# A change to a kernel

A Trainium2 kernel in Tile for eight cores. Each change is traced through the code before it is run; then its result is given, and at the end why.

## The inputs

From the reference program:

~~~python
kernel_name = 'mk_seq_preln_d2_jaxref_r8_ad51bc'
~~~

The reference program's inputs, by name, type and shape, before any split over the cores:

~~~text
L0_attn_x: bfloat16 [2, 1024, 128]
L0_attn_ln_gamma: bfloat16 [128]
L0_attn_ln_beta: bfloat16 [128]
L0_attn_w_qkv: bfloat16 [128, 3072]
L0_attn_w_out: bfloat16 [1024, 128]
L0_ffn_switch_w: bfloat16 [128, 8]
L0_ffn_switch_b: bfloat16 [8]
L0_ffn_w1: bfloat16 [8, 128, 512]
L0_ffn_b1: bfloat16 [8, 512]
L0_ffn_w2: bfloat16 [8, 512, 128]
L0_ffn_b2: bfloat16 [8, 128]
L1_attn_Wq: bfloat16 [128, 128]
L1_attn_bq: bfloat16 [128]
L1_attn_Wk: bfloat16 [128, 128]
L1_attn_bk: bfloat16 [128]
L1_attn_Wv: bfloat16 [128, 128]
L1_attn_bv: bfloat16 [128]
L1_attn_Wo: bfloat16 [128, 128]
L1_attn_bo: bfloat16 [128]
L1_ffn_W_r: bfloat16 [128, 128]
L1_ffn_W_k: bfloat16 [128, 128]
L1_ffn_W_v: bfloat16 [128, 128]
L1_ffn_mu_r: bfloat16 [128]
L1_ffn_mu_k: bfloat16 [128]
~~~

## The kernel

This version passes the check below. Parts that the changes do not touch are left out, as marked.

~~~python
import itertools
import numpy as np
import ml_dtypes
from concourse import mybir, bass
from concourse.libnrt import get_dma_mask_from_physical, logical_to_physical_core_id
ACT = mybir.ActivationFunctionType
ALU = mybir.AluOpType
BF = mybir.dt.bfloat16
F32 = mybir.dt.float32
AX = mybir.AxisListType
POOL = mybir.EngineType.Pool
GROUPS = [list(range(8))]
HALVES = [[0, 1, 2, 3], [4, 5, 6, 7]]
EPS = 1e-5
def input_shard_spec():
    return {"L0_attn_x": ("core_a", None, None)}
def _bf(a):
    return np.ascontiguousarray(a, dtype=np.float32).astype(ml_dtypes.bfloat16)
def _rope_tables():
    inv = 1.0 / 10000.0 ** (np.arange(0, 64, 2, dtype=np.float32) / 64.0)
    pos = np.maximum(np.arange(1024, dtype=np.float32) - 1.0, 0.0)
    ang = inv[:, None] * pos[None, :]
    c, s = np.cos(ang), np.sin(ang)
    cos = np.concatenate([c, c, c, c], 0)
    sin = np.concatenate([-s, s, -s, s], 0)
    return _bf(np.stack([cos, sin], 1))
def _core_consts():
    t = np.zeros((4, 128, 260), np.float32)
    for j in range(4):
        for s in range(4):
            blk = (j + s) % 4
            t[j, :, 32 * s:32 * s + 32] = 1.0 if blk <= j else 0.0
            t[j, :, 128 + 32 * s:128 + 32 * s + 32] = 1.0 if blk <= j - 1 else 0.0
        t[j, :, 256] = 1.0 if j == 3 else 0.0
        t[j, :, 257] = 0.0 if j == 3 else 1.0
        t[j, :, 258] = 0.0 if j == 0 else 1.0
    return _bf(t)
def _consts():
    c = np.zeros((128, 128 + 4 + 128 + 264 + 128), np.float32)
    c[:, 0:128] = np.eye(128)
    for p in range(128):
        c[p, 128 + (p % 32) // 8] = 1.0
    for a in range(4):
        c[:, 132 + 32 * a + 8 * a:132 + 32 * a + 8 * a + 8] = 1.0
    c[:, 260:260 + 231] = 1.0
    c[:, 524:652] = 1.0
    return _bf(c)
def _masks4(src, dsts):
    legal = [get_dma_mask_from_physical(src, d) for d in dsts]
    used, out = 0, [0] * len(dsts)
    for k in sorted(range(len(dsts)), key=lambda i: bin(legal[i]).count("1")):
        free = [e for e in range(16) if (legal[k] & ~used) >> e & 1][:4]
        assert len(free) == 4
        for e in free:
            out[k] |= 1 << e
            used |= 1 << e
    return out
CHUNKS = [(0, 4), (4, 4)]
def kernel(tc, ins, outs):
    nc = tc.nc
    out = outs[0]
    V, S, G, T = nc.vector, nc.scalar, nc.gpsimd, nc.tensor
    x = ins["L0_attn_x"]
    NCH = len(CHUNKS)
# ... lines 65 to 68 left out
    sb = tc.alloc_tile_pool(name="sb", bufs=1)
    wk = tc.alloc_tile_pool(name="wk", bufs=3)
    psS = tc.alloc_tile_pool(name="psS", bufs=2, space=bass.MemoryType.PSUM)
    psV = tc.alloc_tile_pool(name="psV", bufs=1, space=bass.MemoryType.PSUM)
    psM = tc.alloc_tile_pool(name="psM", bufs=2, space=bass.MemoryType.PSUM)
    def mk(shape, dt, name):
        return sb.tile(shape, dt, name=name)
    count = itertools.count()
    def tk(shape, dt, name):
        return sb.tile(shape, dt, name=f"{name}_{next(count)}")
    def misc(shape, dt=F32):
        return psM.tile(shape, dt, tag="m", name="m")
# ... lines 81 to 91 left out
    W = mk([128, 3, 256], BF, "W")
# ... lines 93 to 98 left out
    ident = cst[:, 0:128]
    amask = cst[:, 128:132]
    onesx = cst[:, 132:260]
    ones = cst[:, 524:652]
# ... lines 103 to 110 left out
    for c, (m0, nm) in enumerate(CHUNKS):
# ... lines 112 to 115 left out
    nc.sync.dma_start(out=ccst[:], in_=d_core[bass.ds(j, 1)].squeeze(0))
    idf = mk([128, 128], F32, "idf")
    nc.sync.dma_start(out=idf[:], in_=d_idf[:, :])
    WO = mk([128, 8, 128], BF, "WO")
    nc.sync.dma_start(out=WO[:], in_=ins["L0_attn_w_out"].rearrange("(k p) d -> p k d", p=128))
# ... lines 121 to 128 left out
    nc.sync.dma_start(out=B1[:], in_=ins["L0_ffn_b1"][:, :])
    B2 = mk([8, 128], BF, "B2")
    nc.sync.dma_start(out=B2[:], in_=ins["L0_ffn_b2"][:, :])
    W2 = mk([128, 8, 4, 128], BF, "W2")
    nc.sync.dma_start(
# ... lines 134 to 143 left out
    S.preload_act_table_set("exp_and_others")
    warm = mk([128, 512], BF, "warm")
    V.memset(warm[:], 0.0)
    def heat(n):
        d = psS.tile([128, 2, 512], F32, name="s")
        for _ in range(n):
            T.matmul(d[:, 0, :], warm[:, 0:128], warm[:], start=True, stop=True)
    heat(16)
    mhalf = mk([128, 8], F32, "mhalf")
    G.memset(mhalf[:], -0.5)
    VT = mk([128, 8, 4, 65], BF, "VT")
    G.memset(VT[:, :, :, 64:65], 1.0)
    VX = mk([128, 8, 4, 128], BF, "VX")
# ... lines 157 to 159 left out
    def swap():
        for s in range(2):
            for u in range(2):
                V.tensor_copy(Wsw[:, s, :, u, :], Wv5[:, s, :, 1 - u, :])
    gbf = mk([128, 2], F32, "gbf")
    S.copy(gbf[:], gb[:])
    xnT = mk([128, 1024], BF, "xnT")
    st = mk([128, 8, 6], F32, "st")
# ... lines 168 to 171 left out
    def ln0_stats(h):
        for g in range(2 * h, 2 * h + 2):
            for m in range(2 * g, 2 * g + 2):
                V.bn_stats(st[:, m, :], xa[:, m, :])
            for m in range(2 * g, 2 * g + 2):
                V.bn_aggr(mv[:, m, :], st[:, m, :])
            gs = slice(2 * g, 2 * g + 2)
            V.tensor_scalar(vv[:, gs], mv[:, gs, 1], 1.0 + EPS, EPS * EPS, ALU.mult, ALU.add)
            G.tensor_tensor(rs[:, gs], vv[:, gs], mhalf[:, 0:2], ALU.pow)
    xzs = {}
    def ln0_scale(h):
        for m in range(4 * h, 4 * h + 4):
            xz = xzs[m] = mk([128, 128], BF, f"xz{m}")
            V.tensor_scalar(xz[:], xa[:, m, :], mv[:, m, 0:1], rs[:, m:m + 1], ALU.subtract, ALU.mult)
    def ln0_out(h):
        for i in range(2):
            pt = misc([128, 2, 128], BF)
            for u in range(2):
                T.transpose(pt[:, u, :], xzs[4 * h + 2 * i + u][:], ident)
            pf = pt[:].rearrange("p a b -> p (a b)")
            o = slice(512 * h + 256 * i, 512 * h + 256 * i + 256)
            if i == 1 and h == 0:
                V.tensor_scalar(xnT[:, o], pf, gbf[:, 0:1], gbf[:, 1:2], ALU.mult, ALU.add)
            else:
                S.activation(xnT[:, o], pf, ACT.Identity, bias=gbf[:, 1:2], scale=gbf[:, 0:1])
    QT = [mk([128, 1024], BF, f"QT{p}") for p in range(2)]
    KT = [mk([128, 1024], BF, f"KT{p}") for p in range(2)]
    have = set()
    def qk_proj(s, p, h, dst):
# ... lines 201 to 204 left out
        t1 = wk.tile([128, 2, 512], BF, name="t1")
        a = psS.tile([128, 2, 512], F32, name="s")
        T.matmul(a[:, 0, :], wa, xnT[:, o], start=True, stop=True)
        T.matmul(a[:, 1, :], wb, xnT[:, o], start=True, stop=True)
        t0 = wk.tile([128, 2, 512], BF, name="t0")
# ... lines 210 to 213 left out
    def qk_late(s, p, h, dst, ns):
# ... lines 215 to 217 left out
        t1 = wk.tile([128, 2, 512], BF, name="t1")
        for i, w in enumerate((wa, wb)):
# ... lines 220 to 225 left out
            yield ns
    def v_proj(t2_, act=False):
        a = misc([128, 2, 256])
        for i in range(2):
            t = 2 * t2_ + i
            T.matmul(a[:, i, :], xnT[:, 128 * t:128 * t + 128], W[:, 2, :], start=True, stop=True)
        o = VT[:, 2 * t2_:2 * t2_ + 2, :, 0:64]
        i_ = a[:].rearrange("p t (h c) -> p t h c", h=4)
        if act:
            S.copy(o, i_)
        else:
            V.tensor_copy(o, i_)
    ln0_stats(0)
# ... lines 239 to 246 left out
    v_proj(0, act=True)
    def rest_proj():
        yield from qk_late(1, 0, 1, KT[0], 450)
        for i in range(1, 4):
            v_proj(i)
            yield 450
        for args in ((0, 1, 0, QT[1]), (1, 1, 0, KT[1]), (1, 1, 1, KT[1])):
            yield from qk_late(*args, 480)
        for args in ((0, 0, 1, QT[0]), (0, 1, 1, QT[1])):
            yield from qk_late(*args, 900)
    WT = mk([128, 7, 128], BF, "WT")
    colf = mk([128, 5], F32, "colf")
    swf = mk([128, 8], F32, "swf")
    onef = mk([1, 128], F32, "onef")
    rowf = mk([1, 136], F32, "rowf")
    iota = mk([128, 8], F32, "iota")
    amf = mk([128, 4], F32, "amf")
    ccf = mk([128, 3], F32, "ccf")
    def consts():
        V.tensor_copy(ccf[:], ccst[:, 256:259])
        V.tensor_copy(amf[:], amask)
        V.tensor_copy(swf[:], sw[:])
        G.memset(onef[:], 1.0)
        V.tensor_copy(rowf[:], rows[:])
        for e in range(8):
            G.memset(iota[:, e:e + 1], float(e))
        yield 600
        for g0, g1 in ((0, 4), (4, 7)):
            pw = misc([128, 4, 128], BF)
            for i in range(g0, g1):
                T.transpose(pw[:, i - g0, :], Wraw[:, i, :], ident)
            V.tensor_copy(WT[:, g0:g1, :], pw[:, 0:g1 - g0, :])
            yield 600
        V.tensor_copy(colf[:], cols[:])
        yield 600
    def group_send(srcs, dst, dst_of):
        with tc.collective(replica_groups=GROUPS, shared_outs=[dst], sems=1, alternate_barrier_sems=True) as cc:
            (r,) = cc.sems
            for arm in tc.SwitchCoreId([POOL], n=128):
                me = arm.logical % 8
                base = arm.logical - me
                g0 = me - me % 4
                phys = [logical_to_physical_core_id(base + g0 + k, node_id_4=arm.node_id_4) for k in range(4)]
                masks = _masks4(arm.pa.phys, phys)
                cc.remote_dma_fused([
                    bass.RemoteDMATransfer(
                        srcs=[bass.Src(srcs(k))],
                        dsts=[bass.Dst(dst_of(me % 4, k), rid=arm.pa.rid, pnc=phys[k] % 8, write_sem=r.sem)],
                        dma_engine_mask=masks[k],
                    )
                    for k in range(4)
                ])
            cc.wait_inc(r, 16, acquire=[dst])
    def layer_norm(xt, n, o):
        s6 = tk([128, 6], F32, name="s6")
        m2 = tk([128, 2], F32, name="m2")
        r1 = tk([128, 1], F32, name="r1")
        ve = tk([128, 1], F32, name="ve")
        V.bn_stats(s6[0:n, :], xt)
        V.bn_aggr(m2[0:n, :], s6[0:n, :])
        V.tensor_scalar(ve[0:n, :], m2[0:n, 1:2], EPS, None, ALU.add)
        G.tensor_tensor(r1[0:n, :], ve[0:n, :], mhalf[0:n, 0:1], ALU.pow)
        V.tensor_scalar(o, xt, m2[0:n, 0:1], r1[0:n, 0:1], ALU.subtract, ALU.mult)
    def ln_steps(xt, n, o, extra=None):
        s6 = tk([128, 6], F32, name="s6")
        m2 = tk([128, 2], F32, name="m2")
        r1 = tk([128, 1], F32, name="r1")
        ve = tk([128, 1], F32, name="ve")
        V.bn_stats(s6[0:n, :], xt)
        V.bn_aggr(m2[0:n, :], s6[0:n, :])
        V.tensor_scalar(ve[0:n, :], m2[0:n, 1:2], EPS, None, ALU.add)
        G.tensor_tensor(r1[0:n, :], ve[0:n, :], mhalf[0:n, 0:1], ALU.pow)
        if extra:
            extra()
        yield 1500
        V.tensor_scalar(o, xt, m2[0:n, 0:1], r1[0:n, 0:1], ALU.subtract, ALU.mult)
        yield 450
    RC = [[mk([128, 128 * nm], BF, f"R{c}{p}") for p in range(2)] for c, (m0, nm) in enumerate(CHUNKS)]
# ... lines 325 to 340 left out
    def attn_all():
        pvs = {}
        def scores(c, p, u):
# ... lines 344 to 346 left out
            s = psS.tile([128, 2, 512], F32, name="s")
# ... lines 348 to 355 left out
            pt = wk.tile([128, 2, per, nq], BF, name="pt")
            S.activation(pt[:].rearrange("p a i q -> p a (i q)"), s[:, :, 0:per * nq], ACT.Exp, scale=0.125)
            return pt
        def values(c, p, u, pt):
            m0, nm = CHUNKS[c]
            per = 4 // nm
            if u == 0:
                pvs[c, p] = [psV.tile([128, 4, 65], F32, name=f"pv{a}") for a in range(2)]
            pv = pvs[c, p]
            for i in range(per):
                t = per * u + i
                for a in range(2):
                    for m in range(nm):
                        T.matmul(
                            pv[a][:, m, :], pt[:, a, i, 128 * m:128 * m + 128], VT[:, t, 2 * p + a, :],
                            start=(t == 0 and m == 0), stop=(t == 7), skip_group_check=True,
                        )
            if u < 8 // per - 1:
                return
            cx = wk.tile([128, 4, 2, 64], BF, name="cx")
            for a in range(2):
                rc = wk.tile([128, 4], F32, name="rc")
                V.reciprocal(rc[:, 0:nm], pv[a][:, 0:nm, 64])
                V.tensor_mul(
                    cx[:, 0:nm, a, :], pv[a][:, 0:nm, 0:64], rc[:, 0:nm].unsqueeze(2).to_broadcast([128, nm, 64])
                )
            cf = cx[:].rearrange("p m a c -> p (m a c)")
            R = RC[c][p]
            group_send(lambda k: cf[32 * k:32 * k + 32, 0:128 * nm], R[:], lambda me, k: R[32 * me:32 * me + 32, :])
            sent.add((c, p))
        def ready(w):
            c, p, u = w
            m0, nm = CHUNKS[c]
            need = {(0, p, m0 // 4), (0, p, (m0 + nm - 1) // 4), (1, p, ((u + 1) * (4 // nm) - 1) // 4)}
            return need <= have
        work = [(c, p, u) for c in range(NCH) for p in range(2) for u in range(2 * CHUNKS[c][1])]
        yield from pipeline(work, scores, values, ready, 940)
    x2 = [mk([32 * nm, 128], F32, f"x2{c}") for c, (m0, nm) in enumerate(CHUNKS)]
    pay = [mk([128, 34 * nm], BF, f"pay{c}") for c, (m0, nm) in enumerate(CHUNKS)]
    HT = [mk([128, 4, 34 * nm], BF, f"HT{c}") for c, (m0, nm) in enumerate(CHUNKS)]
    halo_src = mk([128, 2, 9], BF, "halo_src")
    G.memset(halo_src[:, :, 0:1], 0.0)
    def tail(c, idle):
        m0, nm = CHUNKS[c]
        n = 32 * nm
        def evac(o, i, alt):
            if idle and alt:
                S.copy(o, i)
            else:
                V.tensor_copy(o, i)
        cts = []
        for p in range(2):
            while (c, p) not in sent:
                yield 100
            yield 3300
            pt = misc([128, 4, 128], BF)
            for m in range(nm):
                T.transpose(pt[:, m, :], RC[c][p][:, 128 * m:128 * m + 128], ident)
            ct = tk([128, 4, 4, 32], BF, name="ct")
            V.tensor_copy(
                ct[:, :, 0:nm, :].rearrange("p h m r -> p m h r"),
                pt[:, 0:nm, :].rearrange("p m (h r) -> p m h r", h=4),
            )
            cts.append(ct)
        yield 900
        po = misc([128, 128])
        for p in range(2):
            for hg in range(4):
                T.matmul(
                    po[0:n, :], cts[p][:, hg, 0:nm, :].rearrange("p m r -> p (m r)"), WO[:, 2 * hg + p, :],
                    start=(hg + p == 0), stop=(hg + p == 4), skip_group_check=True,
                )
        x1 = tk([128, 128], F32, name="x1")[0:n, :]
        V.tensor_add(x1, po[0:n, :], xo[c][:])
        yield 600
        tt = tk([128, 128], F32, name="tt")[0:n, :]
        yield from ln_steps(x1, n, tt)
        tb = tk([128, 128], BF, name="tb")[0:n, :]
        V.tensor_copy(tb, tt)
        ptf = misc([128, 128])
        T.transpose(ptf[:, 0:n], tt, idf[0:n, 0:n])
        tTf = tk([128, 128], F32, name="tTf")
        V.tensor_copy(tTf[:, 0:n], ptf[:, 0:n])
        yield 800
        pl = misc([128, 8])
        T.matmul(pl[0:n, :], tTf[:, 0:n], swf[:], start=True, stop=False)
        T.matmul(pl[0:n, :], onef[:, 0:n], rowf[:, 0:8], start=False, stop=True)
        lg = tk([128, 8], F32, name="lg")[0:n, :]
        V.tensor_copy(lg, pl[0:n, :])
        mx = tk([128, 8], F32, name="mx")[0:n, :]
        ix = tk([128, 8], mybir.dt.uint32, name="ix")[0:n, :]
        V.max_with_indices(mx, ix, lg)
        ixf = tk([128, 1], F32, name="ixf")[0:n, :]
        V.tensor_copy(ixf, ix[:, 0:1])
        mask = tk([128, 8], BF, name="mask")[0:n, :]
        V.tensor_scalar(mask, iota[0:n, :], ixf, None, ALU.is_equal)
        yield 1300
        dm = tk([128, 8, 128], BF, name="dm")
        te = tk([128, 8, 128], BF, name="te")
        for h in range(2):
            e0 = slice(4 * h, 4 * h + 4)
            V.tensor_mul(
                dm[0:n, e0, 0:n], ident[0:n, 0:n].unsqueeze(1).to_broadcast([n, 4, n]),
                mask[:, e0].unsqueeze(2).to_broadcast([n, 4, n]),
            )
        nm_ = tk([128, 1], F32, name="nm")[0:n, :]
        V.tensor_scalar(nm_, mx[:, 0:1], -1.0, None, ALU.mult)
        yield 900
        pes = []
        for h in range(2):
            e0 = slice(4 * h, 4 * h + 4)
            pe = misc([128, 4, 128])
            T.matmul(pe[:, :, 0:n], tb, dm[0:n, e0, 0:n], start=True, stop=True)
            evac(te[:, e0, 0:n], pe[:, :, 0:n], h == 0)
            yield 500
        ex = tk([128, 8], F32, name="ex")[0:n, :]
        den = tk([128, 1], F32, name="den")[0:n, :]
        S.activation(ex, lg, ACT.Exp, bias=nm_, accum_out=den)
        pm = misc([8, 128], BF)
        T.transpose(pm[:, 0:n], mask, ident[0:n, 0:n])
        mT = tk([8, 128], BF, name="mT")[:, 0:n]
        V.tensor_copy(mT, pm[:, 0:n])
        gate = tk([128, 1], F32, name="gate")[0:n, :]
        V.reciprocal(gate, den)
        gm = tk([128, 8], F32, name="gm")[0:n, :]
        V.tensor_scalar(gm, mask, gate, 0.5, ALU.mult, ALU.mult)
        yield 700
        gl = tk([128, 4, 128], BF, name="gl")
        xhs, ths = [], []
        for h in range(2):
            xh = tk([128, 2, 128], BF, name="xh")[:, :, 0:n]
            for fs in ((0, 1),) if idle else ((0,), (1,)):
                ph = misc([128, 2, 128])
                for f2 in fs:
                    f = 2 * h + f2
                    for e in range(8):
                        T.matmul(
                            ph[:, f2, 0:n], W1[:, e, 128 * f:128 * f + 128], te[:, e, 0:n], start=(e == 0), stop=False
                        )
                    T.matmul(ph[:, f2, 0:n], B1[:, 128 * f:128 * f + 128], mT, start=False, stop=True)
                fs_ = slice(fs[0], fs[-1] + 1)
                evac(xh[:, fs_], ph[:, fs_, 0:n], True)
                if fs == (0,):
                    yield 900
            sq = tk([128, 2, 128], BF, name="sq")[:, :, 0:n]
            V.tensor_mul(sq, xh, xh)
            V.tensor_scalar(sq, sq, 0.044715, 1.0, ALU.mult, ALU.add)
            V.tensor_mul(sq, sq, xh)
            yield 1500
            th = tk([128, 2, 128], BF, name="th")[:, :, 0:n]
            S.activation(th, sq, ACT.Tanh, scale=0.7978845608028654)
            xhs.append(xh)
            ths.append(th)
        pb = misc([128, 128])
        T.matmul(pb[0:n, :], mT, B2[:], start=True, stop=True)
        xc = x2[c][:]
        V.scalar_tensor_tensor(xc, pb[0:n, :], gate, x1, ALU.mult, ALU.add)
        for h in range(2):
            V.scalar_tensor_tensor(gl[:, 2 * h:2 * h + 2, 0:n], ths[h], 1.0, xhs[h], ALU.add, ALU.mult)
        yield 1500
        xd = tk([128, 128], F32, name="xd")[0:n, :]
        for h in range(2):
            py = misc([128, 4, 128])
            for f in range(4):
                T.matmul(
# ... lines 521 to 523 left out
            for i in range(4):
                e = 4 * h + i
                if e == 1:
                    V.tensor_scalar(xd, py[0:n, i, :], gm[:, e:e + 1], None, ALU.mult)
                else:
                    o = xd if i % 2 else xc
                    V.scalar_tensor_tensor(o, py[0:n, i, :], gm[:, e:e + 1], o, ALU.mult, ALU.add)
            if h == 0:
                yield 1000
        V.tensor_add(xc, xc, xd)
        x2b = tk([128, 128], BF, name="x2b")[0:n, :]
        h2 = tk([128, 128], BF, name="h2")[0:n, :]
        yield from ln_steps(xc, n, h2, lambda: V.tensor_copy(x2b, xc))
        pt = misc([128, 2, 128], BF)
        T.transpose(pt[:, 1, 0:n], x2b, ident[0:n, 0:n])
        T.transpose(pt[:, 0, 0:n], h2, ident[0:n, 0:n])
        pc = pay[c]
        evac(pc[:, 0:n], pt[:, 0, 0:n], True)
        hl = halo_src[:, :, m0 + 1:m0 + nm + 1]
        V.tensor_copy(hl, pt[:, :, 0:n].rearrange("p u (m r) -> p u m r", r=32)[:, :, :, 31])
        hs = tk([128, 2, 4], F32, name="hs")[:, :, 0:nm]
        V.tensor_scalar(hs, halo_src[:, :, m0:m0 + nm], ccf[:, 0:1], None, ALU.mult)
        V.scalar_tensor_tensor(
            pc[:, n:n + 2 * nm].rearrange("p (u m) -> p u m", u=2), hl, ccf[:, 1:2], hs, ALU.mult, ALU.add
        )
        H = HT[c]
        group_send(lambda k: pc[:], H[:], lambda me, k: H[:, (me - k) % 4, :])
        yield 3600
    Q4 = [mk([128, 4, 33 * nm], BF, f"Q4{c}") for c, (m0, nm) in enumerate(CHUNKS)]
    K1 = mk([128, 8, 128], BF, "K1")
    KA = mk([128, 8, 128], BF, "KA")
    KB = mk([128, 8, 128], BF, "KB")
    VM = mk([128, 8, 128], BF, "VM")
    VXv = VX[:].rearrange("p t a (g b d) -> p t a g b d", g=4, b=4)
    done = set()
    def prep(c, idle):
        m0, nm = CHUNKS[c]
        n = 32 * nm
        H = HT[c]
        ms = slice(m0, m0 + nm)
        pk = misc([128, 4, 128])
        T.matmul(pk[:, :, 0:n], WT[:, 1, :], H[:, :, 0:n], start=True, stop=True)
        ko = K1[:, ms, :].rearrange("p m (s r) -> p s m r", s=4)
        ki = pk[:, :, 0:n].rearrange("p s (m r) -> p s m r", r=32)
        if idle:
            S.activation(ko[:, 0:2], ki[:, 0:2], ACT.Identity, bias=colf[:, 1:2])
            V.tensor_scalar(ko[:, 2:4], ki[:, 2:4], colf[:, 1:2], None, ALU.add)
        else:
            V.tensor_scalar(ko, ki, colf[:, 1:2], None, ALU.add)
        yield 400
        pq = misc([128, 4, 33])
        T.matmul(pq[:, 0:nm, 1:33], WT[:, 0, :], H[:, 0, 0:n], start=True, stop=True, skip_group_check=True)
        T.matmul(pq[:, 0:nm, 0], WT[:, 0, :], H[:, 3, n:n + nm], start=True, stop=True, skip_group_check=True)
        for a in range(4):
            V.tensor_scalar(
                Q4[c][:, a, :], pq[:, 0:nm, :].rearrange("p m r -> p (m r)"), colf[:, 0:1], amf[:, a:a + 1],
                ALU.add, ALU.mult,
            )
        yield 400
        V.tensor_mul(KA[:, ms, :], K1[:, ms, :], ccst[:, 0:128].unsqueeze(1).to_broadcast([128, nm, 128]))
        (V if idle else G).tensor_mul(
            KB[:, ms, :], K1[:, ms, :], ccst[:, 128:256].unsqueeze(1).to_broadcast([128, nm, 128])
        )
        yield 400
        pvv = misc([128, 4, 128])
        for m in range(nm):
            for s in range(4):
                T.matmul(
                    pvv[32 * s:32 * s + 32, m, :], H[:, s, 32 * m:32 * m + 32], WT[:, 2, :],
                    start=True, stop=True, tile_position=(0, 32 * s), skip_group_check=True,
                )
        if idle:
            S.copy(VM[:, ms, :], pvv[:, 0:nm, :])
        else:
            V.tensor_copy(VM[:, ms, :], pvv[:, 0:nm, :])
        Vv = VM[:, ms, :].rearrange("p t (g a d) -> p t g a d", g=4, a=4)
        for a in range(4):
            V.tensor_copy(VXv[:, ms, a, :, a, :], Vv[:, :, :, a, :])
        done.add(c)
        yield 400
    nd = []
    started = set()
    def pv_mm(o, bank, quads, lhs, rhs, tp):
        st_ = any((bank, q) not in started for q in quads)
        started.update((bank, q) for q in quads)
        T.matmul(o, lhs, rhs, start=st_, stop=False, tile_position=tp, skip_group_check=True)
    left = {}
    def wait_window(c):
        while left.get(c, 1):
            yield 100
        yield 400
    def window_all():
        def chunks_of(c):
            m0, nm = CHUNKS[c]
            items = [(t, m) for t in range(m0 + nm) for m in range(max(t, m0), m0 + nm)]
            return [items[i:i + 3] for i in range(0, len(items), 3)]
        def runs_of(ch):
            runs, i = [], 0
            while i < len(ch):
                k = i
                while k + 1 < len(ch) and ch[k + 1][0] == ch[i][0]:
                    k += 1
                runs.append((ch[i][0], ch[i][1], k - i + 1, i))
                i = k + 1
            return runs
        def scores(c, ch, gp):
            m0, nm = CHUNKS[c]
            s = psS.tile([128, 2, 512], F32, name="s")
# ... lines 632 to 648 left out
            pt = wk.tile([128, 2, 4, 99], BF, name="pt1")
            S.activation(pt[:, :, :, 0:w], sv[:, :, :, 0:w], ACT.Exp, scale=float(8.0 ** -0.5))
            return pt
        def values(c, ch, gp, pt):
            if not nd:
                nd.extend(psV.tile([128, 264], F32, name=f"pv{a}") for a in range(2))
            num, dnm = nd
            for t, m, k, off in runs_of(ch):
                for a in range(4):
# ... lines 658 to 664 left out
                    for gi in range(2):
                        g = (2 * gp + gi + 2) % 4
                        pv_mm(
                            dnm[32 * g:32 * g + 32, 33 * m:33 * (m + k)], 1, [g],
                            onesx[:, 32 * a:32 * a + 32], r[:, gi, :], (0, 32 * g),
                        )
            left[c] -= 1
        work = [(c, ch, gp) for c in range(NCH) for ch in chunks_of(c) for gp in range(2)]
        left.update({c: sum(w[0] == c for w in work) for c in range(NCH)})
        yield from pipeline(work, scores, values, lambda w: w[0] in done, 760)
    masked_done = set()
    def masked(c):
        num, dnm = nd
        m0, nm = CHUNKS[c]
        for t in range(m0 + 1, 8):
            hi = min(t, m0 + nm)
            o = slice(33 * m0, 33 * hi)
            rhs = cst[:, 260:260 + 33 * (hi - m0)]
            pv_mm(num[:, o], 0, range(4), VM[:, t, :], rhs, None)
            pv_mm(dnm[:, o], 1, range(4), ones, rhs, None)
        masked_done.add(c)
        yield 300
    bob = rows[:, 8:136]
    qd = [nc.sync, nc.scalar]
    def finish(c):
        yield from wait_window(c)
        while c not in masked_done:
            yield 100
        num, dnm = nd
        m0, nm = CHUNKS[c]
        n, w = 32 * nm, 33 * nm
        o = slice(33 * m0, 33 * m0 + w)
        rd = tk([128, 132], F32, name="rd")[:, 0:w]
        V.reciprocal(rd[0:64], dnm[64:128, o])
        V.reciprocal(rd[64:128], dnm[0:64, o])
        V.tensor_mul(rd, num[:, o], rd)
        rv = rd.rearrange("p (m r) -> p m r", r=33)
        c8 = tk([128, 4], BF, name="c8")[:, 0:nm]
        V.tensor_scalar(c8, rv[:, :, 0], colf[:, 2:3], None, ALU.add)
        cT = tk([128, 128], BF, name="cT")[:, 0:n]
        V.tensor_scalar(cT.rearrange("p (m r) -> p m r", r=32), rv[:, :, 1:33], colf[:, 2:3], None, ALU.add)
        h3T = tk([128, 4, 33], BF, name="h3T")[:, 0:nm, :]
        yield 2200
        p8 = misc([4, 128])[0:nm, :]
        T.matmul(p8, c8, WT[:, 3, :], start=True, stop=False)
        T.matmul(p8, HT[c][:, 3, n + nm:n + 2 * nm], ident, start=False, stop=False)
        T.matmul(p8, ones[0:1, 0:nm], bob, start=False, stop=True)
        px = misc([128, 128])[0:n, :]
        T.matmul(px, cT, WT[:, 3, :], start=True, stop=False)
        T.matmul(px, ones[0:1, 0:n], bob, start=False, stop=True)
        x8 = tk([4, 128], F32, name="x8")[0:nm, :]
        V.tensor_copy(x8, p8)
        x3 = tk([128, 128], F32, name="x3")[0:n, :]
        V.tensor_add(x3, px, x2[c][:])
        h3 = tk([128, 128], BF, name="h3")[0:n, :]
        layer_norm(x3, n, h3)
        h8 = tk([4, 128], BF, name="h8")[0:nm, :]
        layer_norm(x8, nm, h8)
        yield 2600
        pt = misc([128, 128], BF)[:, 0:n]
        T.transpose(pt, h3, ident[0:n, 0:n])
        V.tensor_copy(h3T[:, :, 1:33], pt.rearrange("p (m r) -> p m r", r=32))
        p8t = misc([128, 4], BF)[:, 0:nm]
        T.transpose(p8t, h8, ident[0:nm, 0:nm])
        if m0 == 0:
            V.tensor_scalar(h3T[:, 0:1, 0], p8t[:, 0:1], ccf[:, 2:3], None, ALU.mult)
            V.tensor_copy(h3T[:, 1:nm, 0], p8t[:, 1:nm])
        else:
            V.tensor_copy(h3T[:, :, 0], p8t)
        dx = tk([128, 4, 32], BF, name="dx")[:, 0:nm, :]
        V.tensor_sub(dx, h3T[:, :, 1:33], h3T[:, :, 0:32])
        xr = tk([128, 128], BF, name="xr")[:, 0:n]
        xk = tk([128, 128], BF, name="xk")[:, 0:n]
        for dst, i in ((xk, 4), (xr, 3)):
            V.scalar_tensor_tensor(
                dst.rearrange("p (m r) -> p m r", r=32), dx, colf[:, i:i + 1], h3T[:, :, 0:32], ALU.mult, ALU.add
            )
        yield 1200
        pk = misc([128, 128])[:, 0:n]
        T.matmul(pk, WT[:, 5, :], xk, start=True, stop=True)
        pr = misc([128, 128])[0:n, :]
        T.matmul(pr, xr, WT[:, 4, :], start=True, stop=True)
        rl = tk([128, 128], F32, name="rl")[:, 0:n]
        V.tensor_scalar(rl, pk, 0.0, None, ALU.max)
        ka = tk([128, 128], BF, name="ka")[:, 0:n]
        V.tensor_mul(ka, rl, rl)
        sg = tk([128, 128], F32, name="sg")[0:n, :]
        S.activation(sg, pr, ACT.Tanh, scale=0.5)
        V.tensor_scalar(sg, sg, 0.5, 0.5, ALU.mult, ALU.add)
        yield 900
        pw = misc([128, 128])[0:n, :]
        T.matmul(pw, ka, WT[:, 6, :], start=True, stop=True)
        V.tensor_mul(sg, sg, pw)
        fin = mk([n, 128], BF, f"fin{c}")
        V.tensor_add(fin[:], sg, x3)
        yield 500
        allo = mk([n, 8, 128], BF, f"allo{c}")
# ... lines 762 to 768 left out
        for m in range(nm):
            for b in range(2):
                (qd[i % 2] if c == NCH - 1 else nc.sync).dma_start(out=ov[b, m0 + m], in_=av[32 * m:32 * m + 32, b])
                i += 1
        yield 100
    def main():
        yield from attn_all()
        yield from window_all()
    def chain(*gs):
        for g in gs:
            yield from g
    sides = [[0, g] for g in (
        chain(rest_proj(), consts(), tail(0, False), prep(0, False)),
        chain(tail(1, True), prep(1, True), masked(0), masked(1)),
        finish(0),
        finish(1),
    )]
    clock, m = 0, main()
    while m or sides:
        if m:
            d = next(m, None)
            if d is None:
                m = None
            else:
                clock += d
        if not m and sides:
            clock = max(clock, min(s[0] for s in sides))
        for s in list(sides):
            if s[0] <= clock:
                d = next(s[1], None)
                if d is None:
                    sides.remove(s)
                else:
                    s[0] = clock + d
    sched.__exit__(None, None, None)
    for pool in (psM, psV, psS, wk, sb):
        pool.release()
~~~

## The check

Each version is built for the chip and then run in the instruction-level simulator with its race detector on. The run must end, and the outputs must be finite and agree with the reference within bounds. A version can fail by a data race, a semaphore race, a deadlock, NaN or inf, wrong values, a read of memory that it has not written, or a refusal by the build. The simulator fills memory that was never written with NaN and refuses most reads of bytes that still belong to an earlier tile. Tile gives a tile its slot at its first write; tiles of one tag take their slots in the order in which the code first writes them, while other ready work may be reordered; a deadlock over slots is found when the kernel is built. The race detector takes semaphore waits and drains, with what follows from them, as order. Queue order serves between TensorE's matmuls and transposes, except in the row-tile case below; on another engine it does not order a compute instruction's write after an earlier compute instruction's read, whatever the distance. It also counts as data races, when nothing orders them, two engines on one PSUM bank and 32-partition quadrant, reads included; two matmuls from different row tiles of one tiling mode into one bank and quadrant; and two Pool instructions in which different Q7 cores both read or both write the same 16 partitions, the cores being counted from each operand's start partition. A wait on an engine's compute instruction covers its earlier compute instructions. Most reads of SBUF or PSUM bytes last written under another tensor's name are refused, padding included.

## Change 1, to the kernel above

~~~diff
--- before.py
+++ after.py
@@ -144,10 +144,13 @@
     S.preload_act_table_set("exp_and_others")
     warm = mk([128, 512], BF, "warm")
     V.memset(warm[:], 0.0)
-    def heat(n):
-        d = psS.tile([128, 2, 512], F32, name="s")
+    nd = []
+    def heat(n, w=512):
+        if nd:
+            return
+        d = psV.tile([128, 512], F32, name="pv0")
         for _ in range(n):
-            T.matmul(d[:, 0, :], warm[:, 0:128], warm[:], start=True, stop=True)
+            T.matmul(d[:, 0:w], warm[:, 0:128], warm[:, 0:w], start=True, stop=True)
     heat(16)
     mhalf = mk([128, 8], F32, "mhalf")
     G.memset(mhalf[:], -0.5)
@@ -257,19 +260,34 @@
     WT = mk([128, 7, 128], BF, "WT")
     colf = mk([128, 5], F32, "colf")
     swf = mk([128, 8], F32, "swf")
+    iota = mk([128, 8], F32, "iota")
     onef = mk([1, 128], F32, "onef")
+    G.memset(onef[:], 1.0)
+    meanf = mk([128, 128], F32, "meanf")
+    G.memset(meanf[:], 1.0 / 128)
+    for e in range(8):
+        G.memset(iota[:, e:e + 1], float(e))
     rowf = mk([1, 136], F32, "rowf")
-    iota = mk([128, 8], F32, "iota")
     amf = mk([128, 4], F32, "amf")
     ccf = mk([128, 3], F32, "ccf")
+    swb = mk([128, 8], F32, "swb")
+    bqa = mk([128, 4], F32, "bqa")
+    bvb = mk([128, 128], BF, "bvb")
+    WX = mk([128, 4, 128], BF, "WX")
+    muc = mk([128, 2], F32, "muc")
+    iotu = mk([128, 8], mybir.dt.uint32, "iotu")
     def consts():
         V.tensor_copy(ccf[:], ccst[:, 256:259])
         V.tensor_copy(amf[:], amask)
         V.tensor_copy(swf[:], sw[:])
-        G.memset(onef[:], 1.0)
         V.tensor_copy(rowf[:], rows[:])
-        for e in range(8):
-            G.memset(iota[:, e:e + 1], float(e))
+        V.tensor_copy(iotu[:], iota[:])
+        yield 600
+        ps = misc([128, 2, 8])
+        T.matmul(ps[:, 0, :], meanf[:], swf[:], start=True, stop=True)
+        T.matmul(ps[:, 1, :], onef[:], rowf[:, 0:8], start=True, stop=True)
+        V.tensor_sub(swf[:], swf[:], ps[:, 0, :])
+        V.tensor_copy(swb[:], ps[:, 1, :])
         yield 600
         for g0, g1 in ((0, 4), (4, 7)):
             pw = misc([128, 4, 128], BF)
@@ -279,6 +297,17 @@
             yield 600
         V.tensor_copy(colf[:], cols[:])
         yield 600
+    def consts2():
+        V.tensor_scalar(bqa[:], amf[:], colf[:, 0:1], None, ALU.mult)
+        V.tensor_scalar(bvb[:], ones, colf[:, 2:3], None, ALU.mult)
+        V.tensor_scalar(muc[:], colf[:, 3:5], -1.0, 1.0, ALU.mult, ALU.add)
+        yield 300
+        for i in range(2):
+            V.tensor_scalar(WX[:, 2 * i, :], WT[:, 4 + i, :], colf[:, 3 + i:4 + i], None, ALU.mult)
+            V.tensor_scalar(WX[:, 2 * i + 1, :], WT[:, 4 + i, :], muc[:, i:i + 1], None, ALU.mult)
+            yield 300
+        V.tensor_scalar(WT[:, 6, :], WT[:, 6, :], 0.5, None, ALU.mult)
+        yield 300
     def group_send(srcs, dst, dst_of):
         with tc.collective(replica_groups=GROUPS, shared_outs=[dst], sems=1, alternate_barrier_sems=True) as cc:
             (r,) = cc.sems
@@ -398,6 +427,7 @@
     def tail(c, idle):
         m0, nm = CHUNKS[c]
         n = 32 * nm
+        hot = (lambda k: heat(k, 256)) if idle and c == NCH - 1 else (lambda k: None)
         def evac(o, i, alt):
             if idle and alt:
                 S.copy(o, i)
@@ -407,7 +437,7 @@
         for p in range(2):
             while (c, p) not in sent:
                 yield 100
-            yield 3300
+            yield 3300 if p else 1000
             pt = misc([128, 4, 128], BF)
             for m in range(nm):
                 T.transpose(pt[:, m, :], RC[c][p][:, 128 * m:128 * m + 128], ident)
@@ -417,7 +447,8 @@
                 pt[:, 0:nm, :].rearrange("p m (h r) -> p m h r", h=4),
             )
             cts.append(ct)
-        yield 900
+        hot(2)
+        yield 800
         po = misc([128, 128])
         for p in range(2):
             for hg in range(4):
@@ -425,65 +456,76 @@
                     po[0:n, :], cts[p][:, hg, 0:nm, :].rearrange("p m r -> p (m r)"), WO[:, 2 * hg + p, :],
                     start=(hg + p == 0), stop=(hg + p == 4), skip_group_check=True,
                 )
+        hot(2)
         x1 = tk([128, 128], F32, name="x1")[0:n, :]
         V.tensor_add(x1, po[0:n, :], xo[c][:])
-        yield 600
-        tt = tk([128, 128], F32, name="tt")[0:n, :]
-        yield from ln_steps(x1, n, tt)
-        tb = tk([128, 128], BF, name="tb")[0:n, :]
-        V.tensor_copy(tb, tt)
+        s6 = tk([128, 6], F32, name="s6")[0:n, :]
+        m2 = tk([128, 2], F32, name="m2")[0:n, :]
+        r1 = tk([128, 1], F32, name="r1")[0:n, :]
+        ve = tk([128, 1], F32, name="ve")[0:n, :]
+        V.bn_stats(s6, x1)
+        V.bn_aggr(m2, s6)
+        V.tensor_scalar(ve, m2[:, 1:2], EPS, None, ALU.add)
+        G.tensor_tensor(r1, ve, mhalf[0:n, 0:1], ALU.pow)
+        yield 700
         ptf = misc([128, 128])
-        T.transpose(ptf[:, 0:n], tt, idf[0:n, 0:n])
+        T.transpose(ptf[:, 0:n], x1, idf[0:n, 0:n])
+        hot(2)
         tTf = tk([128, 128], F32, name="tTf")
         V.tensor_copy(tTf[:, 0:n], ptf[:, 0:n])
-        yield 800
+        tb = tk([128, 128], BF, name="tb")[0:n, :]
+        V.tensor_scalar(tb, x1, m2[:, 0:1], None, ALU.subtract)
+        yield 700
         pl = misc([128, 8])
-        T.matmul(pl[0:n, :], tTf[:, 0:n], swf[:], start=True, stop=False)
-        T.matmul(pl[0:n, :], onef[:, 0:n], rowf[:, 0:8], start=False, stop=True)
+        T.matmul(pl[0:n, :], tTf[:, 0:n], swf[:], start=True, stop=True)
+        hot(4)
         lg = tk([128, 8], F32, name="lg")[0:n, :]
-        V.tensor_copy(lg, pl[0:n, :])
+        V.scalar_tensor_tensor(lg, pl[0:n, :], r1, swb[0:n, :], ALU.mult, ALU.add)
         mx = tk([128, 8], F32, name="mx")[0:n, :]
         ix = tk([128, 8], mybir.dt.uint32, name="ix")[0:n, :]
         V.max_with_indices(mx, ix, lg)
-        ixf = tk([128, 1], F32, name="ixf")[0:n, :]
-        V.tensor_copy(ixf, ix[:, 0:1])
         mask = tk([128, 8], BF, name="mask")[0:n, :]
-        V.tensor_scalar(mask, iota[0:n, :], ixf, None, ALU.is_equal)
-        yield 1300
+        V.tensor_tensor(mask, iotu[0:n, :], ix[:, 0:1].to_broadcast([n, 8]), ALU.is_equal)
+        mrs = tk([128, 8], BF, name="mrs")[0:n, :]
+        V.tensor_scalar(mrs, mask, r1, None, ALU.mult)
         dm = tk([128, 8, 128], BF, name="dm")
         te = tk([128, 8, 128], BF, name="te")
         for h in range(2):
             e0 = slice(4 * h, 4 * h + 4)
             V.tensor_mul(
                 dm[0:n, e0, 0:n], ident[0:n, 0:n].unsqueeze(1).to_broadcast([n, 4, n]),
-                mask[:, e0].unsqueeze(2).to_broadcast([n, 4, n]),
+                mrs[:, e0].unsqueeze(2).to_broadcast([n, 4, n]),
             )
         nm_ = tk([128, 1], F32, name="nm")[0:n, :]
         V.tensor_scalar(nm_, mx[:, 0:1], -1.0, None, ALU.mult)
-        yield 900
-        pes = []
+        yield 2300
+        pm = misc([8, 128], BF)
+        T.transpose(pm[:, 0:n], mask, ident[0:n, 0:n])
+        mT = tk([8, 128], BF, name="mT")[:, 0:n]
         for h in range(2):
             e0 = slice(4 * h, 4 * h + 4)
             pe = misc([128, 4, 128])
             T.matmul(pe[:, :, 0:n], tb, dm[0:n, e0, 0:n], start=True, stop=True)
+            if h == 0:
+                V.tensor_copy(mT, pm[:, 0:n])
             evac(te[:, e0, 0:n], pe[:, :, 0:n], h == 0)
-            yield 500
+            if not idle:
+                yield 500
+        hot(3)
+        yield 500
         ex = tk([128, 8], F32, name="ex")[0:n, :]
         den = tk([128, 1], F32, name="den")[0:n, :]
         S.activation(ex, lg, ACT.Exp, bias=nm_, accum_out=den)
-        pm = misc([8, 128], BF)
-        T.transpose(pm[:, 0:n], mask, ident[0:n, 0:n])
-        mT = tk([8, 128], BF, name="mT")[:, 0:n]
-        V.tensor_copy(mT, pm[:, 0:n])
         gate = tk([128, 1], F32, name="gate")[0:n, :]
         V.reciprocal(gate, den)
         gm = tk([128, 8], F32, name="gm")[0:n, :]
         V.tensor_scalar(gm, mask, gate, 0.5, ALU.mult, ALU.mult)
-        yield 700
+        yield 100
         gl = tk([128, 4, 128], BF, name="gl")
         xhs, ths = [], []
         for h in range(2):
             xh = tk([128, 2, 128], BF, name="xh")[:, :, 0:n]
+            sq = tk([128, 2, 128], BF, name="sq")[:, :, 0:n]
             for fs in ((0, 1),) if idle else ((0,), (1,)):
                 ph = misc([128, 2, 128])
                 for f2 in fs:
@@ -494,25 +536,28 @@
                         )
                     T.matmul(ph[:, f2, 0:n], B1[:, 128 * f:128 * f + 128], mT, start=False, stop=True)
                 fs_ = slice(fs[0], fs[-1] + 1)
-                evac(xh[:, fs_], ph[:, fs_, 0:n], True)
-                if fs == (0,):
+                V.tensor_copy(xh[:, fs_], ph[:, fs_, 0:n])
+                if idle:
+                    S.activation(sq, ph[:, :, 0:n], ACT.Square, scale=float(0.044715 ** 0.5))
+                elif fs == (0,):
                     yield 900
-            sq = tk([128, 2, 128], BF, name="sq")[:, :, 0:n]
-            V.tensor_mul(sq, xh, xh)
-            V.tensor_scalar(sq, sq, 0.044715, 1.0, ALU.mult, ALU.add)
-            V.tensor_mul(sq, sq, xh)
-            yield 1500
+            if not idle:
+                V.scalar_tensor_tensor(sq, xh, 0.044715, xh, ALU.mult, ALU.mult)
+            V.scalar_tensor_tensor(sq, sq, 1.0, xh, ALU.add, ALU.mult)
+            if h == 1:
+                hot(5)
+                pb = misc([128, 128])
+                T.matmul(pb[0:n, :], mT, B2[:], start=True, stop=True)
+                xc = x2[c][:]
+                V.scalar_tensor_tensor(xc, pb[0:n, :], gate, x1, ALU.mult, ALU.add)
+            yield 800 if idle else 1300
             th = tk([128, 2, 128], BF, name="th")[:, :, 0:n]
             S.activation(th, sq, ACT.Tanh, scale=0.7978845608028654)
             xhs.append(xh)
             ths.append(th)
-        pb = misc([128, 128])
-        T.matmul(pb[0:n, :], mT, B2[:], start=True, stop=True)
-        xc = x2[c][:]
-        V.scalar_tensor_tensor(xc, pb[0:n, :], gate, x1, ALU.mult, ALU.add)
         for h in range(2):
             V.scalar_tensor_tensor(gl[:, 2 * h:2 * h + 2, 0:n], ths[h], 1.0, xhs[h], ALU.add, ALU.mult)
-        yield 1500
+        yield 900
         xd = tk([128, 128], F32, name="xd")[0:n, :]
         for h in range(2):
             py = misc([128, 4, 128])
@@ -530,6 +575,7 @@
                     V.scalar_tensor_tensor(o, py[0:n, i, :], gm[:, e:e + 1], o, ALU.mult, ALU.add)
             if h == 0:
                 yield 1000
+        hot(4)
         V.tensor_add(xc, xc, xd)
         x2b = tk([128, 128], BF, name="x2b")[0:n, :]
         h2 = tk([128, 128], BF, name="h2")[0:n, :]
@@ -537,6 +583,7 @@
         pt = misc([128, 2, 128], BF)
         T.transpose(pt[:, 1, 0:n], x2b, ident[0:n, 0:n])
         T.transpose(pt[:, 0, 0:n], h2, ident[0:n, 0:n])
+        hot(4)
         pc = pay[c]
         evac(pc[:, 0:n], pt[:, 0, 0:n], True)
         hl = halo_src[:, :, m0 + 1:m0 + nm + 1]
@@ -548,7 +595,8 @@
         )
         H = HT[c]
         group_send(lambda k: pc[:], H[:], lambda me, k: H[:, (me - k) % 4, :])
-        yield 3600
+        hot(8)
+        yield 3300
     Q4 = [mk([128, 4, 33 * nm], BF, f"Q4{c}") for c, (m0, nm) in enumerate(CHUNKS)]
     K1 = mk([128, 8, 128], BF, "K1")
     KA = mk([128, 8, 128], BF, "KA")
@@ -574,11 +622,12 @@
         pq = misc([128, 4, 33])
         T.matmul(pq[:, 0:nm, 1:33], WT[:, 0, :], H[:, 0, 0:n], start=True, stop=True, skip_group_check=True)
         T.matmul(pq[:, 0:nm, 0], WT[:, 0, :], H[:, 3, n:n + nm], start=True, stop=True, skip_group_check=True)
+        pqf = pq[:, 0:nm, :].rearrange("p m r -> p (m r)")
         for a in range(4):
-            V.tensor_scalar(
-                Q4[c][:, a, :], pq[:, 0:nm, :].rearrange("p m r -> p (m r)"), colf[:, 0:1], amf[:, a:a + 1],
-                ALU.add, ALU.mult,
-            )
+            if idle and a < 2:
+                S.activation(Q4[c][:, a, :], pqf, ACT.Identity, bias=bqa[:, a:a + 1], scale=amf[:, a:a + 1])
+            else:
+                V.tensor_scalar(Q4[c][:, a, :], pqf, colf[:, 0:1], amf[:, a:a + 1], ALU.add, ALU.mult)
         yield 400
         V.tensor_mul(KA[:, ms, :], K1[:, ms, :], ccst[:, 0:128].unsqueeze(1).to_broadcast([128, nm, 128]))
         (V if idle else G).tensor_mul(
@@ -601,7 +650,6 @@
             V.tensor_copy(VXv[:, ms, a, :, a, :], Vv[:, :, :, a, :])
         done.add(c)
         yield 400
-    nd = []
     started = set()
     def pv_mm(o, bank, quads, lhs, rhs, tp):
         st_ = any((bank, q) not in started for q in quads)
@@ -695,66 +743,72 @@
         n, w = 32 * nm, 33 * nm
         o = slice(33 * m0, 33 * m0 + w)
         rd = tk([128, 132], F32, name="rd")[:, 0:w]
-        V.reciprocal(rd[0:64], dnm[64:128, o])
-        V.reciprocal(rd[64:128], dnm[0:64, o])
-        V.tensor_mul(rd, num[:, o], rd)
+        V.reciprocal(rd, dnm[:, o])
+        nv = num[:, o].rearrange("p (m r) -> p m r", r=33)
         rv = rd.rearrange("p (m r) -> p m r", r=33)
+        cT = tk([128, 128], BF, name="cT")[:, 0:n]
         c8 = tk([128, 4], BF, name="c8")[:, 0:nm]
-        V.tensor_scalar(c8, rv[:, :, 0], colf[:, 2:3], None, ALU.add)
-        cT = tk([128, 128], BF, name="cT")[:, 0:n]
-        V.tensor_scalar(cT.rearrange("p (m r) -> p m r", r=32), rv[:, :, 1:33], colf[:, 2:3], None, ALU.add)
-        h3T = tk([128, 4, 33], BF, name="h3T")[:, 0:nm, :]
-        yield 2200
+        cv = cT.rearrange("p (m r) -> p m r", r=32)
+        for q in (slice(0, 64), slice(64, 128)):
+            q2 = slice(64 - q.start, 192 - q.stop)
+            V.tensor_mul(cv[q], nv[q, :, 1:33], rv[q2, :, 1:33])
+        for q in (slice(0, 64), slice(64, 128)):
+            q2 = slice(64 - q.start, 192 - q.stop)
+            V.tensor_mul(c8[q], nv[q, :, 0], rv[q2, :, 0])
+        yield 1800
+        px = misc([128, 128])[0:n, :]
+        T.matmul(px, bvb[:, 0:n], WT[:, 3, :], start=True, stop=False)
+        T.matmul(px, ones[0:1, 0:n], bob, start=False, stop=False)
+        T.matmul(px, cT, WT[:, 3, :], start=False, stop=True)
         p8 = misc([4, 128])[0:nm, :]
-        T.matmul(p8, c8, WT[:, 3, :], start=True, stop=False)
+        T.matmul(p8, bvb[:, 0:nm], WT[:, 3, :], start=True, stop=False)
         T.matmul(p8, HT[c][:, 3, n + nm:n + 2 * nm], ident, start=False, stop=False)
-        T.matmul(p8, ones[0:1, 0:nm], bob, start=False, stop=True)
-        px = misc([128, 128])[0:n, :]
-        T.matmul(px, cT, WT[:, 3, :], start=True, stop=False)
-        T.matmul(px, ones[0:1, 0:n], bob, start=False, stop=True)
+        T.matmul(p8, ones[0:1, 0:nm], bob, start=False, stop=False)
+        T.matmul(p8, c8, WT[:, 3, :], start=False, stop=True)
+        x3 = tk([128, 128], F32, name="x3")[0:n, :]
+        V.tensor_add(x3, px, x2[c][:])
         x8 = tk([4, 128], F32, name="x8")[0:nm, :]
         V.tensor_copy(x8, p8)
-        x3 = tk([128, 128], F32, name="x3")[0:n, :]
-        V.tensor_add(x3, px, x2[c][:])
         h3 = tk([128, 128], BF, name="h3")[0:n, :]
-        layer_norm(x3, n, h3)
         h8 = tk([4, 128], BF, name="h8")[0:nm, :]
-        layer_norm(x8, nm, h8)
-        yield 2600
+        lns = ln_steps(x3, n, h3), ln_steps(x8, nm, h8)
+        for g in lns:
+            next(g)
+        yield 2000
+        for g in lns:
+            next(g)
+        yield 450
         pt = misc([128, 128], BF)[:, 0:n]
         T.transpose(pt, h3, ident[0:n, 0:n])
-        V.tensor_copy(h3T[:, :, 1:33], pt.rearrange("p (m r) -> p m r", r=32))
         p8t = misc([128, 4], BF)[:, 0:nm]
         T.transpose(p8t, h8, ident[0:nm, 0:nm])
+        hc = tk([128, 128], BF, name="hc")[:, 0:n]
+        hp = tk([128, 4, 32], BF, name="hp")[:, 0:nm, :]
+        S.copy(hp[:, :, 1:32], pt.rearrange("p (m r) -> p m r", r=32)[:, :, 0:31])
+        V.tensor_copy(hc, pt)
         if m0 == 0:
-            V.tensor_scalar(h3T[:, 0:1, 0], p8t[:, 0:1], ccf[:, 2:3], None, ALU.mult)
-            V.tensor_copy(h3T[:, 1:nm, 0], p8t[:, 1:nm])
+            V.tensor_scalar(hp[:, 0:1, 0], p8t[:, 0:1], ccf[:, 2:3], None, ALU.mult)
+            V.tensor_copy(hp[:, 1:nm, 0], p8t[:, 1:nm])
         else:
-            V.tensor_copy(h3T[:, :, 0], p8t)
-        dx = tk([128, 4, 32], BF, name="dx")[:, 0:nm, :]
-        V.tensor_sub(dx, h3T[:, :, 1:33], h3T[:, :, 0:32])
-        xr = tk([128, 128], BF, name="xr")[:, 0:n]
-        xk = tk([128, 128], BF, name="xk")[:, 0:n]
-        for dst, i in ((xk, 4), (xr, 3)):
-            V.scalar_tensor_tensor(
-                dst.rearrange("p (m r) -> p m r", r=32), dx, colf[:, i:i + 1], h3T[:, :, 0:32], ALU.mult, ALU.add
-            )
-        yield 1200
+            V.tensor_copy(hp[:, :, 0], p8t)
+        hpf = hp.rearrange("p m r -> p (m r)")
+        yield 800
         pk = misc([128, 128])[:, 0:n]
-        T.matmul(pk, WT[:, 5, :], xk, start=True, stop=True)
+        T.matmul(pk, WX[:, 2, :], hc, start=True, stop=False)
+        T.matmul(pk, WX[:, 3, :], hpf, start=False, stop=True)
         pr = misc([128, 128])[0:n, :]
-        T.matmul(pr, xr, WT[:, 4, :], start=True, stop=True)
-        rl = tk([128, 128], F32, name="rl")[:, 0:n]
+        T.matmul(pr, hc, WX[:, 0, :], start=True, stop=False)
+        T.matmul(pr, hpf, WX[:, 1, :], start=False, stop=True)
+        rl = tk([128, 128], BF, name="rl")[:, 0:n]
         V.tensor_scalar(rl, pk, 0.0, None, ALU.max)
         ka = tk([128, 128], BF, name="ka")[:, 0:n]
         V.tensor_mul(ka, rl, rl)
         sg = tk([128, 128], F32, name="sg")[0:n, :]
         S.activation(sg, pr, ACT.Tanh, scale=0.5)
-        V.tensor_scalar(sg, sg, 0.5, 0.5, ALU.mult, ALU.add)
         yield 900
         pw = misc([128, 128])[0:n, :]
         T.matmul(pw, ka, WT[:, 6, :], start=True, stop=True)
-        V.tensor_mul(sg, sg, pw)
+        V.scalar_tensor_tensor(sg, sg, 1.0, pw, ALU.add, ALU.mult)
         fin = mk([n, 128], BF, f"fin{c}")
         V.tensor_add(fin[:], sg, x3)
         yield 500
@@ -778,7 +832,8 @@
         for g in gs:
             yield from g
     sides = [[0, g] for g in (
-        chain(rest_proj(), consts(), tail(0, False), prep(0, False)),
+        chain(rest_proj(), consts(), consts2()),
+        chain(tail(0, False), prep(0, False)),
         chain(tail(1, True), prep(1, True), masked(0), masked(1)),
         finish(0),
         finish(1),
~~~

### Trace

1. Hunks in order.
 - `heat` leaves psS tag "s" for psV tag "pv0" ([128,512] F32), gains a width, and is guarded by `nd`, now created earlier.
 - The memsets of `onef` and `iota` move up. New SBUF tiles are `meanf, swb, bqa, bvb, WX, muc, iotu`. `consts` centres `swf`, and `consts2` is new.
 - `tail` gets heat calls, an inlined norm, raw `x1` transposed, `mrs`, an integer compare, a Square activation, and `pb` moved into the loop.
 - `prep` moves two Q4 slices to ScalarE when idle.
 - `finish` uses a whole reciprocal, crossed multiplies, bias matmuls, paired `ln_steps`, `hc`/`hp` and `WX`.
 - `tail(0)` becomes its own side.

2. Can PSUM hold the heat tile? psS has two tiles of 4 KiB, so 4 banks; psV has pv0 and pv1, 2 banks; psM has 2. That makes 8. A [128,512] F32 tile is 2 KiB, one bank, so pv0 stays one bank.

3. Can a heat tile take pv0 between `values` calls, or while num is live? `hot` is active only for c = 1, and its first call follows both waits on `sent`. `sent.add((1,1))` is traced after the last `tensor_mul` out of `pv[a]`, so no attention tile is used later. Once the window does `nd.extend(...)`, `if nd: return` stops every later heat. A heat tile therefore always precedes num in code order, and its only accessors are its own matmuls. The slot passes on without a cycle.

4. Do heat's written bits leak into num? Heat sets bits in the bank, then `pv_mm` uses start when a (bank, quadrant) is not in `started`. The PSUM page of the Trainium skill says such a matmul clears bits for the bank in the quadrants written. The hidden num lines did not change, and attention tiles already left bits there. Nothing leaks.

5. With `tail(0)` on its own side, does it read `swf`, `swb` or `iotu` before `consts` writes them? A side advances at most once per scheduler turn.
 - `rest_proj` shows 2 + 3 + 6 + 4 = 15 yields if `qk_late` yields twice (partly left out). `consts` adds 5: `swf`, `swb` and `iotu` are traced in its first two. `consts2` adds 4.
 - `tail(0)` needs (0,1) sent, the 16th work item at 940 each. It then waits 3300, 800, 700 and 700 before `pl` reads `swf`.
 - Work for c = 0, p = 1 needs Q and K pieces from `rest_proj`, so a late projection delays `sent` too.
 The margin is several turns. `WT` and `colf`, first needed by `prep(0)`, and `WX`/`bvb`, needed by `finish`, come much later. `pipeline` itself is hidden, but the printed counts close this.

6. Does `tail(1)` read `halo_src` column 4 before `tail(0)` writes it? `tail(0)` takes about 19 µs after (0,1) is sent. `tail(1)` starts about 15 µs later and needs about 14 µs, ending near 29. Order holds.

7. psM has two slots. Is a third tile first written while two still await a later-traced reader?
 - `pm` and pe0 are live together; `pm` is read before `evac` of pe0, and both reads precede pe1.
 - px and p8 are both read before `pt`. `pt` and `p8t` are read before pk. pk and pr are read by `rl` and `sg` before pw. No yield falls with an unread tile.
 No slot cycle follows.

8. Two engines on one bank: idle `ph` is read by `V.tensor_copy` and `S.activation(sq, ...)`; idle `pqf` by both; `pt` by `S.copy` and `V.tensor_copy`. Each pair is within one tile, and Tile orders same-bank accesses of two engines within a tensor. No conflict remains.

9. Router algebra: `ps[:,0]` is the column mean of `swf` over 128 partitions, so x1·(w − mean w) = (x1 − mean x1)·w. Multiplying by `r1` and adding `swb` gives the old logits. The second start=True matmul in that bank clears bits only, and the first group was complete. Expert input: `tb` is centred x1 and `dm` carries `mrs` = mask·r1, so the product is the normalised row, with two more bf16 roundings. `mT` still comes from `mask`.

10. Compare: `iotu` holds 0..7 as uint32 and `ix[:,0:1]` is uint32. Values below 2^24 are exact on VectorE. The bf16 output is 1 or 0.

11. GELU: idle Square with scale sqrt(0.044715) gives 0.044715x²; the other branch forms the same, then (sq+1)·x. `pb` uses `gate`, written before the loop, and `xc` is written before the `py` sums. Consistent.

12. `finish` crossed multiply: for q = 0:64, q2 = 64:128; for 64:128, q2 = 0:64. This matches the old swapped reciprocals. Inputs start in different quadrants: is that the VectorE hang? The skill's vector page restricts it to two SBUF tensor inputs; `nv` is PSUM and only `rv` is SBUF, so one PSUM input is legal too.

13. Bias: `bvb` = colf[:,2] in each column, and bvb^T·WT3 replaces adding it before the product. Both px and p8 get it once, with start on the first matmul only.

14. Shift mix: `hp[:,:,1:32]` takes columns 0..30 and column 0 comes from `p8t`, so all bytes are written. WX 0/1 are WT4·mu3 and WT4·(1−mu3); WX 2/3 likewise with WT5 and mu4. The rows are the contraction partitions, so the scaling is correct. (1+tanh)·pw with WT6 halved once equals the sigmoid product.

15. The paired `ln_steps`: the first `next` stops at 1500, the second writes `o` and stops at 450. Both outputs are written before the transposes. In `prep`, amf·x + bqa equals (x+colf)·amf.

16. Weighing: no fault was met. The riskiest new access is heat's write to pv0 near num's life; `if nd:` with `return` closes it, together with the waits on `sent`. Residual doubt lies in rounding, the mixed-dtype compare and hidden scheduler lines. The forecast is a pass.

Verdict before the run: it passes the check (chance of passing: 77 in 100).

### Result

The version passed the check.

## Why change 1 passed

A near version deadlocked:

~~~text
concourse.bass_interp.DeadlockException: Deadlock detected!
Tile pv0_2068 (needed by I-2069, InstMatmult from kernel.py::150) is waiting for a slot of tag 'pv0' (without tag= or offset=, a tile's tag is its name) of pool 'psV' (bufs=1); all of that tag's slots are held by pv0_1965.
If the tiles on a line above must be live at the same time, raise bufs= for their tag or give some of them another tag.
Core 0, ins I-2070, InstMatmult from kernel.py::150 deadlocked waiting for instruction I-2069, InstMatmult from kernel.py::150 to start in instruction I-2070
[cut]
~~~

From that version to this one:

~~~diff
--- before.py
+++ after.py
@@ -145,5 +145,8 @@
     warm = mk([128, 512], BF, "warm")
     V.memset(warm[:], 0.0)
+    nd = []
     def heat(n, w=512):
+        if nd:
+            return
         d = psV.tile([128, 512], F32, name="pv0")
         for _ in range(n):
@@ -648,5 +651,4 @@
         done.add(c)
         yield 400
-    nd = []
     started = set()
     def pv_mm(o, bank, quads, lhs, rhs, tp):
~~~

The riskiest move is `heat` taking its tile from `psV` under the name "pv0", a tag with one slot (`bufs=1`). The window's accumulator `num` is also a "pv0" tile: `nd.extend(psV.tile([128, 264], F32, name=f"pv{a}") for a in range(2))`. It stays live until `finish` reads `num[:, o]`.

`tail(1, True)` is interleaved with the window, so some of its `hot` calls can come after `num` is first written. A heat tile written then needs the only slot. `num` cannot give it up before the later `pv_mm` matmuls and the reads in `finish`, which are traced after the heat matmul and, for TensorE, queued behind it.

The message shows this: `pv0_2068`, needed by a matmul from `kernel.py::150`, waits while `pv0_1965` holds the slot. The message names the holder only by its tag and number, but the repair identifies it: the added guard drops only the heat calls traced after `nd` is filled, and the first heat tile after that finds the one slot held by `num`.

The near version lacks only `if nd:` / `return` and the early `nd = []`. With them, heat issues nothing once `num` exists. Earlier heat tiles are accessed only by their own matmuls, and the `sent` waits place c = 1's `hot` calls after the last attention read of pv0 in code. The rule, one slot per tag when `bufs=1`, comes from the message and the tile semantics.

The trace in hindsight. The forecast was right, and step 3 decided it, with the guard `if nd: return`. Step 3 says `hot` is "active only for c = 1", which the lambda confirms; the unconditional `heat(16)` precedes attention. Step 2's count of 4 + 2 + 2 = 8 banks recounts. Step 5's "`consts` adds 5" recounts: `consts` now yields 600 twice, twice in the loop and once at the end; its "`consts2` adds 4" also recounts (300, two, 300). Step 5 slips where it has `WT` and `colf` "first needed by `prep(0)`": `consts2` reads both as well, but it follows `consts` in the same chain, so the order holds. Steps 4, 5 and 6 rested on left-out lines: `num` matmuls, `qk_late` and `pipeline`, with turn and microsecond figures estimated. The pass settles the doubts on rounding, the uint32 compare and trace order in the simulator; on a chip they are not run.

To carry over. When filler matmuls are moved onto the tag of a long-lived accumulator in a one-slot pool, check that none can be traced between the accumulator's first write and its last read, and find the line that stops them.
